# A change to a kernel

A Trainium2 kernel in raw Bass. Each change is traced through the code before it is run; then its result is given, and at the end why.

## The inputs

The reference program's inputs, by name, type and shape:

~~~text
L0_attn_a_x: float32 [4, 512, 128]
L0_attn_a_in_proj_w: float32 [256, 128]
L0_attn_a_conv_w: float32 [128, 8]
L0_attn_a_conv_b: float32 [128]
L0_attn_a_x_proj_w: float32 [40, 128]
L0_attn_a_dt_proj_w: float32 [128, 8]
L0_attn_a_dt_proj_b: float32 [128]
L0_attn_a_A_log: float32 [128, 16]
L0_attn_a_D_param: float32 [128]
L0_attn_a_out_proj_w: float32 [128, 128]
L0_attn_a_ln1_g: float32 [128]
L0_attn_a_ln1_b: float32 [128]
L0_attn_a_ln2_g: float32 [128]
L0_attn_a_ln2_b: float32 [128]
L0_attn_a_w1: float32 [512, 128]
L0_attn_a_b1: float32 [512]
L0_attn_a_w2: float32 [128, 512]
L0_attn_a_b2: float32 [128]
L0_attn_b_ln1_g: float32 [128]
L0_attn_b_ln1_b: float32 [128]
L0_attn_b_Wqkv: float32 [128, 384]
L0_attn_b_bqkv: float32 [384]
L0_attn_b_Wo: float32 [128, 128]
L0_attn_b_bo: float32 [128]
L0_attn_b_ln2_g: float32 [128]
L0_attn_b_ln2_b: float32 [128]
L0_attn_b_W1: float32 [128, 512]
L0_attn_b_b1: float32 [512]
L0_attn_b_W2: float32 [512, 128]
L0_attn_b_b2: float32 [128]
L0_ffn_gate_w: float32 [128, 24]
L0_ffn_gate_b: float32 [24]
L0_ffn_w1: float32 [24, 128, 512]
L0_ffn_b1: float32 [24, 512]
L0_ffn_w2: float32 [24, 512, 128]
L0_ffn_b2: float32 [24, 128]
~~~

## The kernel

This version passes the check below. Parts that the changes do not touch are left out, as marked.

~~~python
from contextlib import ExitStack
import numpy as np
import concourse.bass as bass
from concourse import mybir
P = 128
D = 128
NB = 4
T = 512
TT = T // P
NT = NB * TT
NS = 16
NCONV = 8
RANK = 8
FF = 512
FB = FF // P
NE = 24
# ... lines 17 to 19 left out
NH = 16
HD = 8
# ... lines 22 to 32 left out
LEAD = 4
# ... lines 34 to 40 left out
AX_X = mybir.AxisListType.X
class Core:
    def __init__(self, nc, ctx, io, out):
        self.nc, self.ctx, self.io, self.out = nc, ctx, io, out
        self.bank = ctx.enter_context(nc.psum_tensor("bank", [P, 8, T], F32))
# ... lines 46 to 49 left out
        self.ident = self.sb("ident", [P, P])
        self.identb = self.sb("identb", [P, P], BF16)
# ... lines 52 to 68 left out
    def sb(self, name, shape, dt=F32, ctx=None):
        return (ctx or self.ctx).enter_context(self.nc.sbuf_tensor(name, shape, dt))
    def sem(self, name, ctx=None):
        return (ctx or self.ctx).enter_context(self.nc.semaphore(name))
    def tiles(self, k):
        return self.bank[:, k, :].rearrange("p (t n) -> p t n", n=P)
class Stage:
    def __init__(self, core, tag):
        self.core, self.tag, self.ctx = core, tag, ExitStack()
        self.leading, self.sems = [], []
    def sb(self, name, shape, dt=F32):
        return self.core.sb(f"{self.tag}_{name}", shape, dt, self.ctx)
    def sem(self, name):
        s = self.core.sem(f"{self.tag}_{name}", self.ctx)
        self.sems.append(s)
        return s
# ... lines 85 to 106 left out
        self.st, self.tag = st, tag
    def sb(self, name, shape, dt=F32):
        return self.st.sb(f"{self.tag}_{name}", shape, dt)
    def sem(self, name):
        return self.st.sem(f"{self.tag}_{name}")
# ... lines 112 to 114 left out
    def __init__(self, st, name, of=None):
# ... lines 116 to 121 left out
        self.shift = st.sb(name + "_shift", [P, NT])
# ... lines 123 to 126 left out
        self.shift_ready = st.sem(name + "_shift_ready")
# ... lines 128 to 130 left out
def norm_stats(v, ln, src, b):
    tiles = range(b * TT, b * TT + TT)
# ... lines 133 to 162 left out
def keep_busy(pe, core, f, n, ident=None):
# ... lines 164 to 166 left out
def combine(v, core, added, b, layer):
    tiles = range(b * TT, b * TT + TT)
# ... lines 169 to 175 left out
class Experts:
    def __init__(self, core, st, layer, ln_in, room, banks=(2, 3)):
        self.core, self.layer, self.ln_in = core, layer, ln_in
        self.T_BANK, self.R_BANK = banks
        st = self.st = st.part(f"e{layer}")
        sb, sem, lead = st.sb, st.sem, st.lead
# ... lines 182 to 190 left out
        self.ones = sb("ones", [SLOT_TILES, P])
# ... lines 192 to 226 left out
        self.turned, self.xT_ready, self.score_ready, self.score_biased = \
# ... lines 228 to 252 left out
    def load_tables(self, sp):
        e, io = self, self.core.io
        sp.dma_start(e.gate_w[:], io["gate_w"]).then_inc(e.gate_in, 16)
        sp.dma_start(e.gate_b[:], io["gate_b"].partition_broadcast(P)).then_inc(e.gate_in, 16)
        for dst, name in ((e.iota_e, "iota_e"), (e.base_e, "base_e")):
            sp.dma_start(dst[:], io[name].partition_broadcast(P)).then_inc(e.tables_in, 16)
        for dst, name in ((e.below, "below"), (e.onesb, "onesb"), (e.spare, "spare"), (e.partition, "partition"),
                          (e.offset, "offset"), (e.ones, "ones")):
# ... lines 261 to 266 left out
        e, core = self, self.core
# ... lines 268 to 290 left out
    def send(self, g, b, k, tiles=range(TT)):
# ... lines 292 to 304 left out
        e, core = self, self.core
# ... lines 306 to 318 left out
        e, core = self, self.core
# ... lines 320 to 382 left out
        e, core, X, XF = self, self.core, self.core.X, self.core.XN
        bank, layer = core.bank, e.layer
# ... lines 385 to 455 left out
        e, core = self, self.core
# ... lines 457 to 464 left out
    def grade(self, pe, b):
        e, core = self, self.core
        pe.wait_ge(e.xT_ready, LEAD + b + 1)
        pe.wait_ge(e.place_ready, LEAD + b)
        for t in range(TT):
            mm = pe.matmul(core.bank[:, e.R_BANK, t * NE:t * NE + NE], e.xT[:, b % 2, t * P:t * P + P], e.gate_w[:],
                           start=True, stop=True)
        mm.then_inc(e.score_ready, 1)
    def rank(self, pe, b):
# ... lines 474 to 478 left out
        for t in range(1, TT):
            pe.matmul(out[:, t * NE:], e.onesb[:], flat(e.memberb[:, p, 0:TT - t, :]), start=False, stop=False,
                      skip_group_check=True)
# ... lines 482 to 485 left out
        pe.matmul(out.rearrange("p (t e) -> p t e", e=NE), e.onesb[:], e.carry[:, b, :].unsqueeze(1).to_broadcast([P, TT, NE]),
                  start=False, stop=True, skip_group_check=True).then_inc(e.rank_ready, 1)
    def tensor(self, pe):
        e, core = self, self.core
        bank = core.bank
# ... lines 491 to 502 left out
        def step(j, q):
            if e.has(j, 0, False):
                pe.wait_ge(core.slot_in[q], e.gathered + (j // AHEAD) * 16 + 16)
                pe.wait_ge(e.xsT_ready, LEAD + j - 1)
                pe.transpose(core.tiles(q % 2)[:, 0, :], e.xs[:, q, 0:D], core.ident[:]).then_inc(e.slot_turned, 1)
            if e.has(j, 1, False):
# ... lines 509 to 512 left out
                for f in range(FB):
                    mm = pe.matmul(core.tiles(2 + mp)[:, f, :], e.w1b[:, (q + 3) % 4, f * P:f * P + P],
                                   e.xsT[:, mp, :], start=True, stop=True)
                mm.then_inc(e.mm1_done, 1)
            if e.has(j, 2, False):
# ... lines 518 to 521 left out
                for f in range(FB):
                    mm = pe.matmul(core.tiles(4 + mp)[:, 0, :], e.hid[:, mp, f * P:f * P + P],
                                   core.w2all[:, bass.ds(x, 1), f, :].rearrange("p a n -> p (a n)"), start=(f == 0), stop=(f == FB - 1))
                mm.then_inc(e.mm2_done, 1)
        for j in range(SLOT_TILES + 2):
            step(j, j % AHEAD)
def mamba(core, st):
    nc, io, bank, X = core.nc, core.io, core.bank, core.X
# ... lines 530 to 537 left out
    w1 = st.sb("w1", [P, FF])
    b1 = st.sb("b1", [P, FB])
# ... lines 540 to 569 left out
    YZ = DX
# ... lines 571 to 578 left out
    a_exp, a_ready = st.sem("a_exp"), st.sem("a_ready")
# ... lines 580 to 599 left out
    with nc.Block() as block:
        W_LOADS = 11
        @block.sync
        def _(sp):
            def load_x(b):
                sp.dma_start(X[:, b * TT:b * TT + TT, :], io["x"][b].rearrange("(t p) d -> p t d", p=P)).then_inc(x_in[b], 16)
            load_x(0)
            sp.dma_start(core.ident[:], io["ident"]).then_inc(core.consts_in, 16)
            load_x(1)
            sp.dma_start(vec[:], io["vec_a"]).then_inc(vec_in, 16)
            sp.dma_start(convw[:], io["conv_w"]).then_inc(vec_in, 16)
            sp.dma_start(win[:], io["in_proj_t"]).then_inc(win_in, 16)
            load_x(2)
            load_x(3)
            sp.dma_start(pick_s[:], io["pick"]).then_inc(pick_in, 16)
            sp.dma_start(a_neg[:], io["a_log"]).then_inc(alog_in, 16)
            sp.dma_start(wx[:, 0:RANK], io["x_proj_t"][:, 0:RANK]).then_inc(w_in, 16)
            for r in range(3):
                sp.dma_start(wx[:, RANK + 32 * r:RANK + 32 * r + 32],
                             io["x_proj_t"][:, RANK:RANK + 32]).then_inc(w_in, 16)
            sp.dma_start(wdt[:], io["dt_proj_t"]).then_inc(w_in, 16)
            sp.dma_start(wout[:], io["out_proj_t"]).then_inc(w_in, 16)
            sp.dma_start(w1[:], io["a_w1_t"]).then_inc(w_in, 16)
            sp.dma_start(b1[:], io["a_b1_t"]).then_inc(w_in, 16)
            sp.dma_start(w2[:], io["a_w2_t"].rearrange("(f p) n -> p f n", p=P)).then_inc(w_in, 16)
            sp.dma_start(b2[:], io["a_b2"].partition_broadcast(P)).then_inc(w_in, 16)
            sp.dma_start(core.identb[:], io["identb"]).then_inc(w_in, 16)
            for x in range(0, NE, LOAD_EXPERTS):
                sp.dma_start(core.w1all[:, x:x + LOAD_EXPERTS, :],
                             io["e_w1"][x:x + LOAD_EXPERTS].rearrange("e d f -> d e f")).then_inc(core.experts_in, 16)
# ... lines 630 to 643 left out
        def _(g):
# ... lines 645 to 653 left out
            for k in range(NB * NS):
                if on_pool(k + 2):
                    g.wait_ge(b_copied, pool_drives(k + 3))
                    g.tensor_tensor(dbx[3], dbx[3], DX[:, (k + 2) // NS, :],
                                    ALU.mult).then_inc(pool_dbx_ready, 1)
# ... lines 659 to 661 left out
                g.tensor_tensor(hc[:, k % 4, :], h[:, k % 2, :], c_sb[:, k % 2, :], ALU.mult).then_inc(hc_ready, 1)
# ... lines 663 to 665 left out
            g.wait_ge(w_in, 16 * W_LOADS)
# ... lines 667 to 699 left out
        def _(act):
# ... lines 701 to 703 left out
            def turned(b):
# ... lines 705 to 736 left out
            act.wait_ge(w_in, 16 * W_LOADS)
# ... lines 738 to 747 left out
            act.wait_ge(a_ready, 1)
# ... lines 749 to 764 left out
            def bend(b):
                act.wait_ge(ffn_ready, LEAD + b - 1)
                for f in range(FB):
                    act.wait_ge(h1_ready, LEAD + FB * b + f + 1)
                    act.activation(hT[b % 2][:, f, :], bank[:, 4 + f, :], ACT.Relu,
                                   bias=b1[:, f:f + 1]).then_inc(h1_relu, 1)
# ... lines 771 to 784 left out
        def _(v):
# ... lines 786 to 793 left out
            for j in range(PE_TAPS):
                v.tensor_scalar(taps[:, j, :], core.ident[:], convw[:, j:j + 1], None, ALU.mult).then_inc(taps_ready, 1)
            v.tensor_scalar(dskip[:], core.ident[:], vec[:, DSKIP:DSKIP + 1], None, ALU.mult).then_inc(taps_ready, 1)
# ... lines 797 to 811 left out
            def split(b):
# ... lines 813 to 817 left out
                v.tensor_tensor(rest[:], bank[0:96, 3, :], BC[:, b, :], ALU.subtract).then_inc(split_step, 1)
# ... lines 819 to 822 left out
                v.tensor_tensor(BC[64:96, b, :], rest[64:96, :], mid[64:96, :], ALU.subtract).then_inc(bc_split, 1)
# ... lines 824 to 837 left out
            v.tensor_scalar(a_neg[:], a_neg[:], -1.0, None, ALU.mult).then_inc(a_ready, 1)
# ... lines 839 to 842 left out
            v.scalar_tensor_tensor(out=EXPV, in0=DX[:], scalar=1.0, in1=EXPV,
                                   op0=ALU.subtract, op1=ALU.subtract).then_inc(delta_step, 1)
            v.wait_ge(delta_step, 1)
            v.wait_ge(relu_ready, LEAD + NB)
            v.tensor_tensor(RELU, RELU, EXPV, ALU.subtract).then_inc(delta_step, 1)
# ... lines 848 to 852 left out
            v.tensor_tensor(DX[:], DELTA[:], XC[:], ALU.mult).then_inc(dx_ready, 1)
            v.wait_ge(dx_ready, 1)
            def drive(k):
                v.wait_ge(b_ready, LEAD + k + 1)
                v.wait_ge(h_ready, LEAD + k - 3)
                v.tensor_tensor(dbx[k % 4], bank[:, 4 + k % 2, :], DX[:, k // NS, :], ALU.mult).then_inc(dbx_ready, 1)
            def scan(k):
# ... lines 860 to 865 left out
                v.tensor_tensor_scan(h[:, k % 2, :], decay[:, k % 2, :], dbx[k % 4],
                                     0.0, ALU.mult, ALU.add).then_inc(h_ready, 1)
            def gate(b):
                v.wait_ge(hc_summed, LEAD + NS * b + NS)
                v.tensor_tensor(YZ[:, b, :], bank[:, b % 2, :], SZ[:, b, :], ALU.mult).then_inc(yz_ready, 1)
# ... lines 871 to 920 left out
        def _(pe):
# ... lines 922 to 933 left out
            def convolve(b):
                pe.wait_ge(xpad_ready, LEAD + b + 1)
                pe.wait_ge(late_done, LEAD + b - 1)
                for j in range(PE_TAPS):
                    mm = pe.matmul(bank[:, b % 2, :], taps[:, j, :], xpad[b % 2][:, j:j + T],
                                   start=(j == 0), stop=(j == PE_TAPS - 1))
                mm.then_inc(conv_ready, 1)
# ... lines 941 to 961 left out
            pe.wait_ge(w_in, 16 * W_LOADS)
# ... lines 963 to 1005 left out
            for b in range(NB):
                pe.wait_ge(yz_ready, b + 1)
                for t in range(TT):
                    mm = pe.matmul(core.tiles(4 + b)[:, t, :], YZ[:, b, t * P:t * P + P], wout[:], start=True, stop=True)
                mm.then_inc(proj_ready, 1)
# ... lines 1011 to 1024 left out
            def feed_forward(b, tiles=range(TT)):
# ... lines 1026 to 1028 left out
                for t in tiles:
                    for f in range(FB):
                        mm = pe.matmul(core.tiles(p)[:, t, :], hT[p][:, f, t * P:t * P + P], w2[:, f, :],
                                       start=(f == 0), stop=(f == FB - 1))
                if TT - 1 in tiles:
                    mm.then_inc(ffn_ready, 1)
# ... lines 1035 to 1062 left out
def attention(core, st):
    nc, io, bank, X = core.nc, core.io, core.bank, core.X
    UNITS = NB * NH // 4
    ROWS = 6 * HD
# ... lines 1067 to 1069 left out
    SCALE = 1.0 / float(np.sqrt(HD))
    ROT, UN_BANK = (7, 3), (0, 1, 2, 1)
    stacks = nc.dram_tensor("stacks", (2, NB, NH, ROWS, T), BF16).ap()
# ... lines 1073 to 1079 left out
    wo = st.sb("wo", [P, D])
    bo, b2 = st.sb("bo", [P, D]), st.sb("b2", [P, D])
    w1, b1 = st.sb("w1", [P, FF]), st.sb("b1", [P, FB])
    w2 = st.sb("w2", [P, FB, D])
    hide = st.sb("hide", [P, 2, 2, P], BF16)
# ... lines 1085 to 1088 left out
    turned = st.sb("turned", [P, 2, T])
    uT = [turned[:, p, :] for p in range(2)]
    front = st.sb("front", [P, 5 * T])
    qk = front[:, 3 * T:].rearrange("p (x n) -> p x n", n=T)
    tabs = st.sb("tabs", [P, NE * D])
    hT = [core.work[:, NB * p:NB * p + NB, :] for p in range(2)]
# ... lines 1095 to 1105 stand in the diff
    token_major = lambda x: x.rearrange("p b (t d) -> p (b t) d", d=D)
    oT = turned[:, 0, :]
    rsum = st.sb("rsum", [P, TT, 4])
    XA = V
    spaces = [tabs[:, 0:4 * T].bitcast(BF16).rearrange("p (s n) -> p s n", n=T), hT[0][:].rearrange("p f n -> p (f n)").bitcast(BF16)
              .rearrange("p (s n) -> p s n", n=T)]
    QS, KS = ([spaces[q // 2][:, 4 * (q % 2) + 2 * x:4 * (q % 2) + 2 * x + 2, :] for q in range(4)] for x in range(2))
    parts = [front[:, 0:3 * T].bitcast(BF16).rearrange("p (i n) -> p i n", n=T), hT[0][:].rearrange("p f n -> p (f n)").bitcast(BF16)
# ... lines 1114 to 1120 stand in the diff
    un_turned, uT_ready, q_ready, k_ready = map(st.lead, ("un_turned", "uT_ready", "q_ready", "k_ready"))
    qk_ready, rot_ready, v_ready, v_kept = map(st.lead, ("qk_ready", "rot_ready", "v_ready", "v_kept"))
# ... lines 1123 to 1129 stand in the diff
    shift_hi, shift_ready = st.lead("shift_hi"), st.lead("shift_ready")
    shift_turned, low_ready = st.lead("shift_turned"), st.lead("low_ready")
    av_done = [st.lead(f"av_done{n}") for n in range(3)]
    oT_ready, oT_turned, rsum_ready, a_ready = map(st.lead, ("oT_ready", "oT_turned", "rsum_ready", "a_ready"))
    at_turned, aT_ready, proj_ready, xa_ready, xa_added = map(st.sem, ("at_turned", "aT_ready", "proj_ready", "xa_ready", "xa_added"))
    xa_turned, xaT_ready, h1_ready, h1_gelu = map(st.lead, ("xa_turned", "xaT_ready", "h1_ready", "h1_gelu"))
    ffn_ready, x_done, bias_added = st.lead("ffn_ready"), st.lead("x_done"), st.sem("bias_added")
    part_copied, rest_ready = [st.sem(f"part_copied{n}") for n in range(2)], st.sem("rest_ready")
# ... lines 1138 to 1144 stand in the diff
    pair_of = lambda u, n: (ROUNDS[len(PEAKS) * u + n], ROUNDS[len(PEAKS) * u + n] + 1)
    group = lambda a, n=ROWS: slice(64 * a, 64 * a + n)
    scores_of = lambda q, k: FIRST + 2 * ((q + k) % 2)
    def sweep(eng, prepare, step):
        prepare()
        for q in range(4):
            step(q, 0, q, 2, first=(q == 0))
        with eng.Fori(1, UNITS // 4 - 1) as i:
            for q in range(4):
                step(i * 4 + q, i, q, 2)
        for q in range(4):
# ... lines 1156 to 1162 stand in the diff
    room = dict(scratch=spare, w1b=spare, rows1=front[:, 0:NT * ROW], xT=turn_odd[:].rearrange("p a n -> p (a n)"), b2all=tabs[:],
                xs=v_tiles[:, 0:AHEAD * ROW], hid=v_tiles[:, AHEAD * ROW:], ysb=plain[:, 0:4 * D], xsT=plain[:, 4 * D:6 * D])
# ... lines 1165 to 1169 left out
    A_BANK, P_BANK, X_BANK = (0, 0, 0, 1), (1, 1, 1, 1), (0, 1, 0, 1)
    with nc.Block() as block:
        @block.sync
        def _(sp):
            for dst, name in ((vec, "vec_b"), (wqkv, "wqkv")):
                sp.dma_start(dst[:], io[name]).then_inc(qkv_in, 16)
# ... lines 1176 to 1183 stand in the diff
            sp.dma_start(w2[:], io["b_w2"].rearrange("(f p) n -> p f n", p=P)).then_inc(w_in, 16)
            e.load_tables(sp)
# ... lines 1186 to 1196 left out
            def load(u, q):
                for x, S in ((0, QS), (1, KS)):
                    src = flat[x, bass.ds(u * 4, 4)].rearrange("(a s) r n -> a r s n", a=2)
                    for a in range(2):
                        sp.dma_start(S[q][64 * a:64 * a + ROWS, :, :], src[a]).then_inc(unit_in[q], 16)
# ... lines 1202 to 1209 stand in the diff
            for x in range(2):
                for p in range(2):
# ... lines 1212 to 1222 stand in the diff
        @block.gpsimd
        def _(g):
            def times_cos(b):
# ... lines 1226 to 1228 left out
                for x in range(2):
                    g.wait_ge(rope_ready, LEAD + 2 * b + x - 3)
                    g.tensor_tensor(side[b % 2][:, x, :], qk[:, x, :], cos[:], ALU.mult).then_inc(cos_ready, 1)
# ... lines 1232 to 1240 left out
            norm_pool(g, core, ln_0, 1)
            times_cos(3)
# ... lines 1243 to 1249 stand in the diff
                g.memset(va[p][:, :, :, HD:HD + 1], 1.0).then_inc(va_set, 1)
            g.wait_ge(va_set, 4)
# ... lines 1252 to 1266 left out
            g.wait_ge(w_in, 16 * W_LOADS)
# ... lines 1268 to 1297 left out
            g.wait_ge(av_done[2], LEAD + UNITS - 2)
# ... lines 1299 to 1332 left out
        def _(act):
# ... lines 1334 to 1356 left out
            def keep_v(b):
                act.wait_ge(v_ready, LEAD + b + 1)
                act.activation(V[:, b * TT:b * TT + TT, :], core.tiles(6), ACT.Identity).then_inc(v_kept, 1)
# ... lines 1360 to 1387 left out
            def keep_shift(u, p):
                act.wait_ge(shift_turned, LEAD + u + 1)
                act.activation(low[p][:], low_turned, ACT.Identity).then_inc(low_ready, 1)
            def keep_output(u):
                act.wait_ge(av_done[2], LEAD + u + 1)
                act.wait_ge(oT_turned, LEAD + u)
                act.activation(oT[:], bank[:, 7, :], ACT.Identity).then_inc(oT_ready, 1)
# ... lines 1395 to 1401 left out
            def prepare():
                keep_shift(0, 0)
            def step(u, i, q, more, first=False):
                for k in range(STEPS):
                    act.wait_ge(scored, LEAD + STEPS * u + k + 1)
# ... lines 1407 to 1420 stand in the diff
            act.wait_ge(w_in, 16 * W_LOADS)
            def bend(b):
                act.wait_ge(ffn_ready, LEAD + b - 1)
                for f in range(FB):
                    act.wait_ge(h1_ready, LEAD + FB * b + f + 1)
                    act.activation(hT[b % 2][:, f, :], bank[:, H_BANK[f], :], ACT.Gelu,
                                   bias=b1[:, f:f + 1]).then_inc(h1_gelu, 1)
# ... lines 1428 to 1439 left out
        def _(v):
# ... lines 1441 to 1444 left out
            def times_sin(b):
                for x in range(2):
# ... lines 1447 to 1449 left out
                    v.tensor_tensor(turnedqk[b % 2][:, x, :], core.bank[:, ROT[x], :], sin[:], ALU.mult).then_inc(sin_ready, 1)
# ... lines 1451 to 1456 left out
            def take_first(b):
                for x in range(2):
                    t = turnedqk[b % 2][:, x, :]
                    v.wait_ge(part_copied[0], 2 * b + x + 1)
                    v.tensor_tensor(t, t, part[b % 2][x][0], ALU.subtract).then_inc(rest_ready, 1)
            def take_second(b):
                for x in range(2):
# ... lines 1464 to 1477 stand in the diff
            v.wait_ge(rope_in, 16 * 3)
            times_sin(0)
# ... lines 1480 to 1483 left out
                rotate(b)
                take_second(b - 1)
# ... lines 1486 to 1516 stand in the diff
                                .rearrange("p t (h d) -> p t h d", d=HD), o[:, :, :, 0:HD],
                                rsum[:].unsqueeze(3).to_broadcast([P, TT, 4, HD]), ALU.mult).then_inc(a_ready, 1)
            def add_skip(b):
# ... lines 1520 to 1523 left out
                v.tensor_tensor(XA[:, t, :], core.tiles(P_BANK[b]), XB[:, t, :], ALU.add).then_inc(xa_ready, 1)
# ... lines 1525 to 1527 left out
            def scale_xa(b):
                v.wait_ge(ln_2.mean_var_ready, b * TT + TT)
                v.wait_ge(ln_2.rstd_ready, b + 1)
                for t in range(TT):
                    i = b * TT + t
                    v.tensor_scalar(UN2[b][:, t, :], XA[:, i, :], ln_2.mv[:, i, 0:1], ln_2.rs[:, i:i + 1],
# ... lines 1534 to 1546 stand in the diff
                if more == 0:
# ... lines 1548 to 1555 stand in the diff
                    scale_xa(0)
# ... lines 1557 to 1564 stand in the diff
            def finish(b):
                v.wait_ge(xa_added, b + 1)
                v.wait_ge(ffn_ready, LEAD + b + 1)
                v.tensor_tensor(X[:, b * TT:b * TT + TT, :], X[:, b * TT:b * TT + TT, :], core.tiles(b % 2),
# ... lines 1569 to 1589 left out
        def _(pe):
            def turn_un(b):
                pe.wait_ge(ln_1.normed, b * TT + TT)
                for t in range(TT):
                    tr = pe.transpose(core.tiles(UN_BANK[b])[:, t, :], UN[:, b * TT + t, :], core.ident[:])
# ... lines 1595 to 1598 left out
            for b in range(NB):
# ... lines 1600 to 1606 left out
                for t in range(TT):
                    mm = pe.matmul(core.tiles(6)[:, t, :], uT[b % 2][:, t * P:t * P + P], wqkv[:, 2 * D:],
                                   start=True, stop=True)
                mm.then_inc(v_ready, 1)
# ... lines 1611 to 1614 left out
                for x in range(2):
                    pe.wait_ge(sin_ready, LEAD + 2 * b + x - 1)
                    pe.wait_ge(qk_ready, LEAD + 2 * b + x + 1)
# ... lines 1618 to 1627 stand in the diff
                    for h in range(2):
# ... lines 1629 to 1652 stand in the diff
                first_peaks(0, 0)
                pe.wait_ge(qk_ready, LEAD + 2 * NB)
                pe.wait_ge(sin_ready, LEAD + 2 * NB)
                pe.wait_ge(v_kept, LEAD + NB)
                for n in range(1, len(PEAKS)):
                    first_peaks(0, n)
                    keep_busy(pe, core, 7, 1, core.identb)
                pe.wait_ge(unit_in[1], 64)
                first_peaks(1, 0)
                turn_shift(0, 0)
                for n in range(1, len(PEAKS)):
                    first_peaks(1, n)
                    if n < 3:
                        keep_busy(pe, core, 7, 1, core.identb)
# ... lines 1667 to 1677 stand in the diff
                pe.wait_ge(exp_ready, LEAD + STEPS * u + k - 1)
                if k < 2:
                    mm = score(q, f, k, 0, 0)
                elif k < 4:
                    score(q, f, k - 2, 3, 0)
                    mm = score(q, f, k - 2, 1, P)
                else:
                    score(q, f, 0, 2, 0)
                    mm = score(q, f, 1, 2, 2 * P)
                mm.then_inc(scored, 1)
            def outputs(p, kt):
                w = T - kt * P
                for j in range(4):
                    a, s = j // 2, j % 2
                    k, col = ((s, 0), (2 + s, P), (4, 2 * P * s), (2 + s, 0))[kt]
                    mm = pe.matmul(bank[32 * j:32 * j + 32, 7, kt * P:], va[p][:, kt, j, :], prob[k][:, a, col:col + w],
                                   start=(kt == 0), stop=(kt == 2), skip_group_check=True)
                return mm
            def last_outputs(u, p):
                pe.wait_ge(cleared, LEAD + STEPS * u + 5)
                outputs(p, 2).then_inc(av_done[2], 1)
# ... lines 1699 to 1705 stand in the diff
                    pe.wait_ge(peak_read, LEAD + NP * UNITS)
                pe.wait_ge(a_ready, LEAD + 4 * b + 4)
                pe.wait_ge(aT_ready, b)
                for t in range(TT):
                    tr = pe.transpose(core.tiles(A_BANK[b])[:, t, :], A[:, b * TT + t, :], core.ident[:])
                tr.then_inc(at_turned, 1)
            def project_a(b):
                pe.wait_ge(aT_ready, b + 1)
                pe.wait_ge(xa_ready, b)
                for t in range(TT):
                    mm = pe.matmul(core.tiles(P_BANK[b])[:, t, :], aT[b][:, t * P:t * P + P], wo[:], start=True, stop=True)
                mm.then_inc(proj_ready, 1)
            def turn_xa(b):
# ... lines 1719 to 1722 left out
                for t in range(TT):
                    tr = pe.transpose(core.tiles(X_BANK[b])[:, t, :], UN2[b][:, t, :], core.ident[:])
# ... lines 1725 to 1771 stand in the diff
                for f in range(FB):
                    pe.wait_ge(h1_gelu, LEAD + FB * b + f - FB + 1)
                    pe.matmul(bank[:, H_BANK[f], :], w1[:, f * P:f * P + P], row(UT, b),
                              start=True, stop=True).then_inc(h1_ready, 1)
            def feed_forward(b, tiles=range(TT)):
# ... lines 1777 to 1779 left out
                for t in tiles:
                    for f in range(FB):
                        mm = pe.matmul(core.tiles(p)[:, t, :], hT[p][:, f, t * P:t * P + P], w2[:, f, :],
                                       start=(f == 0), stop=(f == FB - 1))
                if TT - 1 in tiles:
                    mm.then_inc(ffn_ready, 1)
            early, late = range(TT // 2), range(TT // 2, TT)
            last_outputs(UNITS - 1, 1)
            hidden(0)
            pe.wait_ge(a_ready, LEAD + UNITS - 1)
            turn_output(UNITS - 1)
# ... lines 1791 to 1818 left out
def build(nc, io, out):
    with ExitStack() as ctx:
        core = Core(nc, ctx, io, out)
        st = Stage(core, "m")
# ... lines 1823 to 1825 left out
        st = Stage(core, "t")
        with st.ctx:
            attention(core, st)
def constants():
    bf16 = mybir.dt.np(BF16)
    line = lambda x: np.ascontiguousarray(x, dtype=np.float32).reshape(-1)
    tile = np.arange(SLOT_TILES)
    inverse = (np.float32(1.0) / np.float32(10000.0) ** (np.arange(0, HD, 2, dtype=np.float32) / np.float32(HD))).astype(np.float32)
    angle = np.tile(np.arange(T, dtype=np.float32)[None, :] * np.tile(inverse, 2)[:, None], (NH, 1))
    swap = np.zeros((HD, HD), np.float32)
    for d in range(HD // 2):
        swap[d + HD // 2, d] = -1.0
# ... lines 1838 to 1851 stand in the diff
                numbers=(P * np.arange(TOPK * NT)[None, :] + np.arange(P)[:, None]).astype(np.float32),
                partition=np.arange(P, dtype=np.float32)[:, None],
                spare=(P * (TOPK * NT + np.arange(SLOT_TILES))[None, :] + np.arange(P)[:, None]).astype(np.float32),
                below=np.triu(np.ones((P, P)), 1).astype(bf16),
                onesb=np.ones((P, P), bf16))
def layout(i):
    a = {k: np.asarray(v) for k, v in i.items()}
    A, B, E = "L0_attn_a_", "L0_attn_b_", "L0_ffn_"
    col = lambda x: x.reshape(-1, P).T
    return dict(
        x=a[A + "x"], in_proj_t=a[A + "in_proj_w"].T, conv_w=a[A + "conv_w"],
        vec_a=np.stack([a[A + n] for n in ("ln1_g", "ln1_b", "conv_b", "dt_proj_b", "D_param", "ln2_g", "ln2_b")], 1),
        x_proj_t=a[A + "x_proj_w"].T, dt_proj_t=a[A + "dt_proj_w"].T, a_log=a[A + "A_log"],
        out_proj_t=a[A + "out_proj_w"].T, a_w1_t=a[A + "w1"].T, a_b1_t=col(a[A + "b1"]),
        a_w2_t=a[A + "w2"].T, a_b2=a[A + "b2"],
        vec_b=np.stack([a[B + n] for n in ("ln1_g", "ln1_b", "ln2_g", "ln2_b")] +
                       [a[B + "bqkv"][0:D], a[B + "bqkv"][D:2 * D]], 1),
        wqkv=a[B + "Wqkv"], bv=a[B + "bqkv"][2 * D:], wo=a[B + "Wo"], bo=a[B + "bo"],
        b_w1=a[B + "W1"], b_b1_t=col(a[B + "b1"]), b_w2=a[B + "W2"], b_b2=a[B + "b2"],
        gate_w=a[E + "gate_w"], gate_b=a[E + "gate_b"], e_w1=a[E + "w1"], e_w2=a[E + "w2"],
        e_b1_t=a[E + "b1"].reshape(NE * FB, P).T, e_b2=a[E + "b2"].reshape(-1),
    )
def kernel(**inputs):
# ... lines 1875 to 1877 left out
    arrays = {k: np.ascontiguousarray(v) for k, v in {**layout(inputs), **constants()}.items()}
    io = {k: nc.dram_tensor(f"in_{k}", v.shape, mybir.dt.from_np(v.dtype), kind="ExternalInput").ap()
# ... lines 1880 to 1884 left out
~~~

## The check

Each version is built for the chip and then run in the instruction-level simulator with its race detector on. The run must end, and the outputs must be finite and agree with the reference within bounds. A version can fail by a data race, a semaphore race, a deadlock, NaN or inf, wrong values, a read of memory that it has not written, or a refusal by the build. The simulator fills memory that was never written with NaN and refuses most reads of bytes that still belong to an earlier tile.

## Change 1, to the kernel above

~~~diff
--- before.py
+++ after.py
@@ -1095,11 +1095,11 @@
     ropes = A[:].rearrange("p (b t) d -> p b (t d)", t=TT)
     side, turnedqk = ([x[:, 2 * i:2 * i + 2, :] for x in (ropes, hT[1])] for i in range(2))
     va = [tabs[:, (4 + p) * T:(5 + p) * T].rearrange("p (t h c) -> p t h c", h=4, c=32) for p in range(2)]
-    peak = [st.sb(f"peak{p}", [P, TT, 2, 2]) for p in range(2)]
-    shift = [st.sb(f"shift{p}", [P, TT, 2, 64], BF16) for p in range(2)]
-    low = [turned[:, 1, p * T // 2:(p + 1) * T // 2].bitcast(BF16) for p in range(2)]
-    low_turned = bank[:, 6, 0:T // 2].bitcast(BF16)
-    spread = st.sb("spread", [P, 4, P], BF16)
+    peak = [st.sb(f"peak{p}", [P, 2, 2, TT]) for p in range(2)]
+    shift = [st.sb(f"shift{p}", [P, 2, 2, 2, TT], BF16) for p in range(2)]
+    SHIFTS = 8 * TT
+    low = [st.sb(f"low{p}", [SHIFTS, P], BF16) for p in range(2)]
+    low_turned = bank[0:SHIFTS, 6, T - P // 2:].bitcast(BF16)
     UN = core.UN
     un_halves = UN[:].rearrange("p t d -> p (t d)").rearrange("p (k a n) -> p k a n", k=2, a=2)
     prob = [un_halves[:, 0], un_halves[:, 1], hT[1][:, 0:2, :], hT[1][:, 2:4, :], turn_odd[:]]
@@ -1114,7 +1114,7 @@
              .rearrange("p (i n) -> p i n", n=T)]
     part = [[[parts[p][:, 3 * x + i, :] for i in range(3)] for x in range(2)] for p in range(2)]
     qkv_in, rope_in, w_in = st.sem("qkv_in"), st.sem("rope_in"), st.sem("w_in")
-    low_set, va_set = st.sem("low_set"), st.sem("va_set")
+    va_set = st.sem("va_set")
     ln_0, ln_2, ln_next = (Norm(st, n) for n in ("ln_0", "ln_2", "ln_next"))
     ln_1 = Norm(st, "ln_1", of=ln_0)
     added = [st.sem("first_added"), st.sem("second_added")]
@@ -1123,7 +1123,8 @@
     cos_ready, sin_ready, rope_ready = map(st.lead, ("cos_ready", "sin_ready", "rope_ready"))
     part_ready = [st.sem(f"part_ready{x}") for x in range(2)]
     part_out = [[st.sem(f"part_out{x}_{p}") for p in range(2)] for x in range(2)]
-    unit_in = [st.sem(f"unit_in{q}") for q in range(4)]
+    unit_in, shift_in = ([st.sem(f"{n}{q}") for q in range(4)] for n in ("unit_in", "shift_in"))
+    ends_in = st.sem("ends_in")
     va_ready = st.lead("va_ready")
     peak_scored, peak_read = st.lead("peak_scored"), st.lead("peak_read")
     scored, exp_ready, cleared = map(st.lead, ("scored", "exp_ready", "cleared"))
@@ -1138,7 +1139,11 @@
     PEAKS = [(3, (0,)), (3, (1,)), (2, (0,)), (2, (1,)), (1, (0, 1)), (0, (0, 1))]
     NP = 2 * len(PEAKS)
     STEPS = 5
-    ACROSS, FIRST, LAST = (0, 1), 2, 4
+    FIRST, LAST = 2, 4
+    HALVES = ((0, 1), (0, 0), (2, 0), (1, 1), (1, 0), (2, 1), (4, 0), (4, 1), (3, 0), (5, 1), (5, 0), (3, 1))
+    home = lambda n, a: 6 if n in (2, 3) else a
+    homes = [home(*x) for x in HALVES]
+    freed_by = lambda i: max(j for j in range(i - NP, i) if homes[j] == homes[i])
     ROUNDS = (0, 2, 4, 0, 2, 4, 0, 2, 4, 2, 4, 0)
     read_before = lambda r: max([i + 1 for i in range(r) if ROUNDS[i] == ROUNDS[r]], default=0)
     read_of = lambda f: max(i + 1 for i in range(len(ROUNDS)) if ROUNDS[i] == f)
@@ -1156,7 +1161,7 @@
             step(UNITS - 4 + q, UNITS // 4 - 1, q, min(2, 3 - q))
     def after(i, q, n):
         return i + (q + n) // 4, (q + n) % 4
-    W_LOADS = 8
+    W_LOADS = 7
     UT = A[:].rearrange("p (b t) d -> p b (t d)", t=TT)
     plain = A[:].rearrange("p t d -> p (t d)")
     spare = UN[:].rearrange("p t d -> p (t d)")
@@ -1176,8 +1181,7 @@
             sp.dma_start(bv[:], io["bv"].partition_broadcast(P)).then_inc(qkv_in, 16)
             for dst, name in ((rot, "rot"), (cos, "cos"), (sin, "sin")):
                 sp.dma_start(dst[:], io[name]).then_inc(rope_in, 16)
-            for dst, name in ((hide, "hide"), (spread, "spread"),
-                              (wo, "wo"), (w1, "b_w1"), (b1, "b_b1_t")):
+            for dst, name in ((hide, "hide"), (wo, "wo"), (w1, "b_w1"), (b1, "b_b1_t")):
                 sp.dma_start(dst[:], io[name]).then_inc(w_in, 16)
             for dst, name in ((bo, "bo"), (b2, "b_b2")):
                 sp.dma_start(dst[:], io[name].partition_broadcast(P)).then_inc(w_in, 16)
@@ -1202,8 +1206,20 @@
             keep(0, 0)
             for x in range(2):
                 sp.wait_ge(part_out[x][0], 16 * PLACED)
+            def load_ends(q):
+                for a in range(2):
+                    sp.dma_start(KS[q][64 * a + ROWS:64 * a + ROWS + 2, :, :], io["ends"]).then_inc(ends_in, 16)
+            def load_shift(u, q):
+                sp.wait_ge(low_ready, LEAD + u + 1)
+                for a in range(2):
+                    for h in range(2):
+                        r = 64 * a + ROWS + h
+                        sp.dma_start(QS[q][r:r + 1, :, :].rearrange("r s (t n) -> (r s t) n", n=P),
+                                     low[q % 2][16 * a + 8 * h:16 * a + 8 * h + 8, :]).then_inc(shift_in[q], 16)
             load(0, 0)
             load(1, 1)
+            load_ends(0)
+            load_ends(1)
             keep(1, 1)
             keep(2, 0)
             keep(3, 1)
@@ -1212,11 +1228,17 @@
                     sp.wait_ge(part_out[x][p], 16 * PLACED * 2)
             load(2, 2)
             load(3, 3)
+            load_ends(2)
+            load_ends(3)
+            load_shift(0, 0)
             with sp.Fori(0, UNITS // 4 - 1) as i:
                 for q in range(4):
                     u = i * 4 + q
+                    load_shift(u + 1, (q + 1) % 4)
                     sp.wait_ge(scored, LEAD + STEPS * u + STEPS)
                     load(u + 4, q)
+            for q in range(1, 4):
+                load_shift(UNITS - 4 + q, q)
             sp.wait_ge(xa_turned, LEAD + NB)
             e.load_bias(sp)
             e.sync(sp)
@@ -1243,7 +1265,6 @@
             norm_pool(g, core, ln_0, 2)
             norm_pool(g, core, ln_0, 3)
             for p in range(2):
-                g.memset(shift[p][:], 0.0).then_inc(low_set, 1)
                 g.memset(va[p][:], 0.0).then_inc(va_set, 1)
             g.wait_ge(va_set, 2)
             for p in range(2):
@@ -1407,14 +1428,14 @@
                     act.wait_ge(av_done[k // 2], LEAD + u)
                     f = scores_of(q, k)
                     act.activation(prob[k], bank[:, f:f + 2, :], ACT.Exp, scale=SCALE).then_inc(exp_ready, 1)
-                    if k == 1 and not first:
+                    if k == 0 and not first:
                         keep_output(u - 1)
+                    if k == 1 and more:
+                        keep_shift(u + 1, 1 - q % 2)
                     if more == 1 and k % 2 == 0:
                         turned_a(k // 2)
                     if more == 0 and k in (1, 3, 4):
                         turned_xa((1, 3, 4).index(k))
-                if more:
-                    keep_shift(u + 1, 1 - q % 2)
             sweep(act, prepare, step)
             keep_output(UNITS - 1)
             act.preload_act_table(ACT.Gelu)
@@ -1464,14 +1485,20 @@
                     v.wait_ge(part_copied[1], 2 * b + x + 1)
                     v.tensor_tensor(part[b % 2][x][2], turnedqk[b % 2][:, x, :], part[b % 2][x][1],
                                     ALU.subtract).then_inc(part_ready[x], 1)
-            def read_peaks(u, p, n, across=ACROSS):
+            def read_half(p, n, a, f):
                 qt, ss = PEAKS[n]
                 w = (qt + 1) * P
+                v.tensor_reduce(peak[p][:, a, ss[0]:ss[-1] + 1, qt],
+                                bank[:, f, 0:len(ss) * w].rearrange("p (j n) -> p j n", n=w),
+                                AX_X, ALU.max).then_inc(peak_read, 1)
+            def read_first(u, n):
                 for a in range(2):
                     v.wait_ge(peak_scored, LEAD + NP * u + 2 * n + a + 1)
-                    v.tensor_reduce(peak[p][:, qt, a, ss[0]:ss[-1] + 1],
-                                    bank[:, across[a], 0:len(ss) * w].rearrange("p (j n) -> p j n", n=w),
-                                    AX_X, ALU.max).then_inc(peak_read, 1)
+                    read_half(u, n, a, pair_of(u, n)[a])
+            def read_peaks(u, p, halves):
+                for i in halves:
+                    v.wait_ge(peak_scored, LEAD + NP * u + i + 1)
+                    read_half(p, *HALVES[i], homes[i])
             for b in range(NB):
                 join(b)
             v.wait_ge(qkv_in, 16 * 3)
@@ -1486,31 +1513,32 @@
             times_sin(NB - 1)
             take_first(NB - 2)
             rotate(NB - 1)
-            read_peaks(0, 0, 0, pair_of(0, 0))
+            read_first(0, 0)
             take_second(NB - 2)
-            read_peaks(0, 0, 1, pair_of(0, 1))
+            read_first(0, 1)
             take_first(NB - 1)
-            read_peaks(0, 0, 2, pair_of(0, 2))
+            read_first(0, 2)
             take_second(NB - 1)
-            v.wait_ge(low_set, 2)
             def split_peaks(u, p):
                 v.wait_ge(peak_read, LEAD + NP * u + NP)
                 apart(v, core)
-                v.tensor_scalar(shift[p][:, :, :, 0:2], peak[p][:], -1.0, None, ALU.mult).then_inc(shift_hi, 1)
+                v.tensor_scalar(shift[p][:, :, 0, :, :], peak[p][:], -1.0, None, ALU.mult).then_inc(shift_hi, 1)
                 v.wait_ge(shift_hi, LEAD + u + 1)
                 apart(v, core)
-                v.scalar_tensor_tensor(out=shift[p][:, :, :, 32:34], in0=peak[p][:], scalar=-1.0,
-                                       in1=shift[p][:, :, :, 0:2], op0=ALU.mult, op1=ALU.subtract).then_inc(shift_ready, 1)
+                v.scalar_tensor_tensor(out=shift[p][:, :, 1, :, :], in0=peak[p][:], scalar=-1.0,
+                                       in1=shift[p][:, :, 0, :, :], op0=ALU.mult, op1=ALU.subtract).then_inc(shift_ready, 1)
             def prepare():
                 for n in range(3, len(PEAKS)):
-                    read_peaks(0, 0, n, pair_of(0, n))
+                    read_first(0, n)
                 split_peaks(0, 0)
                 for n in range(len(PEAKS)):
-                    read_peaks(1, 1, n, pair_of(1, n))
-            def normalise(u):
+                    read_first(1, n)
+            def normalise(u, coming=None):
                 v.wait_ge(oT_turned, LEAD + u + 1)
-                o = core.tiles(6).rearrange("p t (h c) -> p t h c", c=32)
+                o = core.tiles(7).rearrange("p t (h c) -> p t h c", c=32)
                 v.reciprocal(rsum[:], o[:, :, :, HD]).then_inc(rsum_ready, 1)
+                if coming:
+                    read_peaks(*coming)
                 v.wait_ge(rsum_ready, LEAD + u + 1)
                 apart(v, core)
                 v.tensor_tensor(A[:, bass.ds(u // 4 * TT, TT), bass.ds(u % 4 * 32, 32)]
@@ -1534,13 +1562,10 @@
                                     ALU.subtract, ALU.mult).then_inc(ln_2.normed, 1)
             def step(u, i, q, more, first=False):
                 p = q % 2
-                if more > 1:
-                    read_peaks(u + 2, p, 0)
                 if more:
                     split_peaks(u + 1, 1 - p)
                 if more > 1:
-                    for n in range(1, 4):
-                        read_peaks(u + 2, p, n)
+                    read_peaks(u + 2, p, range(5))
                 if more == 1:
                     add_skip(0)
                     measure_xa(0)
@@ -1548,8 +1573,11 @@
                     add_skip(2)
                     measure_xa(2)
                     scale_xa(1)
-                if not first:
-                    normalise(u - 1)
+                between = (u + 2, p, range(5, 6)) if more > 1 else None
+                if first:
+                    read_peaks(*between)
+                else:
+                    normalise(u - 1, between)
                 if more == 1:
                     add_skip(1)
                     measure_xa(1)
@@ -1557,8 +1585,7 @@
                 if more == 0:
                     scale_xa(2)
                 if more > 1:
-                    for n in range(4, len(PEAKS)):
-                        read_peaks(u + 2, p, n)
+                    read_peaks(u + 2, p, range(6, NP))
             sweep(v, prepare, step)
             normalise(UNITS - 1)
             e.number_rows(v)
@@ -1618,10 +1645,10 @@
                     pe.matmul(bank[:, ROT[x], :], rot[:], qk[:, x, :], start=True, stop=True).then_inc(rot_ready, 1)
             pe.wait_ge(w_in, 16 * W_LOADS)
             pe.wait_ge(uT_ready, LEAD + NB)
-            def cross(u, q, n, a, across):
+            def cross(q, n, a, f):
                 qt, ss = PEAKS[n]
                 w = (qt + 1) * P
-                out = [bank[:, across[a], i * w:i * w + w] for i in range(len(ss))]
+                out = [bank[:, f, i * w:i * w + w] for i in range(len(ss))]
                 for i, s in enumerate(ss):
                     pe.matmul(out[i], QS[q][group(a), s, qt * P:qt * P + P], KS[q][group(a), s, 0:w],
                               start=True, stop=False, skip_group_check=True)
@@ -1629,24 +1656,19 @@
                         mm = pe.matmul(out[i][:, qt * P:], hide[group(a, 64), 0, h, :], hide[group(a, 64), 1, h, :],
                                        start=False, stop=(h == 1), skip_group_check=True)
                 mm.then_inc(peak_scored, 1)
-            def peaks(u, q, n):
-                for a in range(2):
-                    pe.wait_ge(peak_read, LEAD + NP * u + 2 * n - 1 + a)
-                    cross(u, q, n, a, ACROSS)
+            def peaks(u, q, i):
+                pe.wait_ge(peak_read, LEAD + NP * u + freed_by(i) + 1)
+                cross(q, *HALVES[i], homes[i])
             def first_peaks(u, n):
                 seen = read_before(len(PEAKS) * u + n)
                 for a in range(2):
                     if seen:
                         pe.wait_ge(peak_read, LEAD + 2 * seen - 1 + a)
-                    cross(u, u, n, a, pair_of(u, n))
+                    cross(u, n, a, pair_of(u, n)[a])
             def turn_shift(u, p):
                 pe.wait_ge(shift_ready, LEAD + u + 1)
-                pe.wait_ge(a_ready, LEAD + u - 1)
                 apart(pe, core)
-                for t in range(TT):
-                    mm = pe.transpose(low_turned[:, t * P:t * P + P], shift[p][:, t, :, :].rearrange("p a n -> p (a n)"),
-                                      core.identb[:])
-                mm.then_inc(shift_turned, 1)
+                pe.transpose(low_turned, shift[p][:].rearrange("p a h s t -> p (a h s t)"), core.identb[:]).then_inc(shift_turned, 1)
             def prepare():
                 keep_busy(pe, core, 2, 4)
                 pe.wait_ge(unit_in[0], 64)
@@ -1667,11 +1689,8 @@
             def score(q, f, s, kt, col):
                 w = T - kt * P
                 for a in range(2):
-                    pe.matmul(bank[:, f + a, col:col + w], KS[q][group(a), s, kt * P:kt * P + P],
-                              QS[q][group(a), s, kt * P:], start=True, stop=False, skip_group_check=True)
-                for a in range(2):
-                    mm = pe.matmul(bank[:, f + a, col:col + w], spread[group(a, 34), 2 * a + s, :],
-                                   low[q % 2][group(a, 34), kt * P:], start=False, stop=True, skip_group_check=True)
+                    mm = pe.matmul(bank[:, f + a, col:col + w], KS[q][group(a, ROWS + 2), s, kt * P:kt * P + P],
+                                   QS[q][group(a, ROWS + 2), s, kt * P:], start=True, stop=True, skip_group_check=True)
                 return mm
             def scores(u, q, k):
                 f = scores_of(q, k)
@@ -1699,7 +1718,7 @@
             def turn_output(u):
                 pe.wait_ge(oT_ready, LEAD + u + 1)
                 for t in range(TT):
-                    mm = pe.transpose(core.tiles(6)[:, t, :], oT[:, t * P:t * P + P], core.ident[:])
+                    mm = pe.transpose(core.tiles(7)[:, t, :], oT[:, t * P:t * P + P], core.ident[:])
                 mm.then_inc(oT_turned, 1)
             def turn_a(b):
                 if b == 0:
@@ -1725,47 +1744,57 @@
                 tr.then_inc(xa_turned, 1)
             def step(u, i, q, more, first=False):
                 p, (i2, q2) = q % 2, after(i, q, 2)
-                def coming_peaks(n):
+                def coming_peaks(*halves):
                     if more > 1:
-                        peaks(u + 2, q2, n)
-                    elif more == 1 and n < 5:
+                        for i in halves:
+                            peaks(u + 2, q2, i)
+                def tail(n):
+                    if more == 1 and n < 5:
                         (turn_a, project_a)[n % 2](n // 2)
                     elif more == 0 and n == 0:
                         project_a(2)
                     elif more == 0 and n in (1, 2, 5):
                         turn_xa((1, 2, 5).index(n))
-                pe.wait_ge(low_ready, LEAD + u + 1)
-                if first:
-                    pe.wait_ge(peak_read, LEAD + 2 * read_of(FIRST))
-                scores(u, q, 0)
                 if more > 1:
                     pe.wait_ge(unit_in[q2], 64 * (i2 + 1))
+                if first:
+                    pe.wait_ge(ends_in, 16 * 8)
+                    pe.wait_ge(peak_read, LEAD + 2 * NP)
                 coming_peaks(0)
-                if first:
-                    pe.wait_ge(peak_read, LEAD + 2 * read_of(LAST))
-                scores(u, q, 1)
+                pe.wait_ge(shift_in[q], 64 * (i + 1))
+                scores(u, q, 0)
+                tail(0)
+                coming_peaks(1)
                 if not first:
                     last_outputs(u - 1, 1 - p)
-                coming_peaks(1)
+                tail(1)
+                coming_peaks(2, 3)
+                scores(u, q, 1)
+                coming_peaks(4)
+                if more:
+                    turn_shift(u + 1, 1 - p)
+                if not first:
+                    turn_output(u - 1)
+                coming_peaks(5)
                 scores(u, q, 2)
+                tail(2)
+                coming_peaks(6, 7)
                 scores(u, q, 3)
-                coming_peaks(2)
+                coming_peaks(8)
                 pe.wait_ge(va_ready, LEAD + u + 1)
                 pe.wait_ge(cleared, LEAD + STEPS * u + 2)
                 if not first:
-                    pe.wait_ge(oT_ready, LEAD + u)
+                    pe.wait_ge(a_ready, LEAD + u)
                 outputs(p, 0).then_inc(av_done[0], 1)
-                coming_peaks(3)
-                if not first:
-                    turn_output(u - 1)
+                tail(3)
+                coming_peaks(9)
                 scores(u, q, 4)
-                coming_peaks(4)
+                tail(4)
+                coming_peaks(10, 11)
                 pe.wait_ge(cleared, LEAD + STEPS * u + 4)
                 outputs(p, 1)
-                if more:
-                    turn_shift(u + 1, 1 - p)
                 outputs(p, 3).then_inc(av_done[1], 1)
-                coming_peaks(5)
+                tail(5)
             sweep(pe, prepare, step)
             def hidden(b):
                 pe.wait_ge(xaT_ready, LEAD + b + 1)
@@ -1838,14 +1867,11 @@
         swap[d, d + HD // 2] = 1.0
     later = np.triu(np.full((P, P), FAR, np.float32), 1)
     eye = np.eye(P, dtype=np.float32)
-    spread = np.zeros((P, 4, P), np.float32)
-    for j in range(4):
-        spread[[64 * (j // 2) + j % 2, 64 * (j // 2) + 32 + j % 2], j, :] = 1.0
     split = lambda x: np.tile(x.reshape(2, 64, P).transpose(1, 0, 2), (2, 1, 1))
     hide = np.stack([split(eye), split(later)], 1)
     return dict(cos=np.cos(angle), sin=np.sin(angle), rot=np.kron(np.eye(NH, dtype=np.float32), swap),
                 hide=hide.astype(bf16),
-                spread=spread.astype(bf16), ident=eye, identb=eye.astype(bf16),
+                ends=np.ones((2, 2, T), bf16), ident=eye, identb=eye.astype(bf16),
                 pick=np.tile(np.eye(32, dtype=np.float32), (3, 1)),
                 iota_e=line(np.arange(NE)), base_e=line(REGION * np.arange(NE)), ones=np.ones((SLOT_TILES, P), np.float32),
                 offset=np.stack([0 * tile, P * tile, -P * tile], 1).astype(np.float32),
~~~

### Trace

1. Hunks in order:
- `peak`, `shift`, `low`, `low_turned` are reshaped. `low` becomes its own [32, 128] bf16 tile, and `low_turned` becomes partitions 0-31, bank 6, fp32 columns 448-511. `spread` goes.
- `low_set` goes; `shift_in[0..3]` and `ends_in` come.
- `HALVES`, `homes`, `freed_by` replace `ACROSS`; peaks now live in banks 0, 1, 6.
- `W_LOADS` goes 8 to 7, and the `spread` load goes.
- sync: `load_ends` writes K rows 48-49 and 112-113; `load_shift` writes the same Q rows.
- gpsimd: the `shift` memset goes.
- ACT: `keep_output` moves to k=0 and `keep_shift` to k=1.
- DVE: `read_half`, `read_first`, `read_peaks`, the split layout; `normalise` reads bank 7.
- PE: `peaks`, one-transpose `turn_shift`, one-matmul `score`, `turn_output` into bank 7, a new `step` order.
- constants: `ends` replaces `spread`.

2. Load counts. `w_in` gets hide, wo, w1, b1 (4), bo, b2 (2), w2 (1): 7, matching `W_LOADS = 7`. `ends_in` gets 4 slots x 2 = 8, matching `16 * 8`. `shift_in[q]` gets four DMAs, 64 per unit, matching `64 * (i + 1)`. These close.

3. Shift layout. `shift[p]` flattens as a*16 + h*8 + s*4 + t, 32 columns. The transpose gives [32, 128]. `low[q % 2][16 * a + 8 * h: +8]` is (s, t) by n; the destination row has 2 x 512 elements, viewed as 8 x 128. With K rows of ones, the 50-row product adds high and low parts for each query. Both `ends` and its slice are [2, 2, 512]. Values close. The destination view folds a single partition into an eight-entry leading dim stepping 128 elements; the Trainium skill's DMA page says the partition comes from dim 0. How the builder lowers a one-partition view is not printed, so this stays a small doubt.

4. Are the new Q rows overwritten under a reader? Slot q rows 48-49 are read by `scores(u, q, *)` only, since `cross` uses `group(a)`, 48 rows. For u=4, `load_shift(4, 0)` is in iteration 3, after iteration 0 waited `scored >= LEAD + 5`. Closed. The loop issues shifts 1 to 12, then 13, 14, 15 follow, and 0 comes before.

5. Is `low[p]` reused too early? `keep_shift(u+2)` runs in step u+1 after score 1, which PE issues after `shift_in` for units u and u+1. Closed. `shift[p]` and `peak[p]` are rewritten only after `peak_scored` values that PE posts after the old transpose. Closed. `low` no longer aliases `turned`, and `oT` is guarded by `oT_turned`.

6. Peak banks. homes = [1,0,6,1,0,6,0,1,6,1,0,6]. `freed_by(0)` = -3, so the wait is 12u - 2: ten reads of the previous unit, half 9 included. `freed_by(5)` = 2, wait 12u + 3. `freed_by(8)` = 5, wait 12u + 6. `freed_by(11)` = 8. The first step waits `peak_read >= LEAD + 24`, all reads of units 0 and 1. Within the peak family each home is ordered. Every (qt, s, a) is covered once.

7. Deadlock in a middle step, u=5. PE: half 0, score 0, half 1, `last_outputs(4)`, halves 2 and 3, score 1, half 4, `turn_shift(6)`, `turn_output(4)`, half 5. DVE: `split_peaks(6)`, reads 0-4, then the `oT_turned` wait, reciprocal, read 5, multiply. ACT: exp 0, `keep_output(4)` once `av_done[2]` is posted, exp 1, `keep_shift(6)`. Half 8 needs read 5, which needs only `turn_output(4)` and half 5. `outputs(p, 0)` waits `a_ready >= LEAD + 5`, the end of `normalise(4)`. No cycle.

8. The tail. u=14: `turn_a(0)`, then `last_outputs(13)`, then `project_a(0)`, whose `aT_ready` comes from ACT k=0 after `keep_output(13)`. `add_skip(0)` frees DVE for `normalise(13)`, and `outputs` follows. u=15: `project_a(2)` needs ACT step 14's k=4 only. The cycle closes nowhere.

9. Bank 7. `turn_output` waits `oT_ready`, so ACT has finished with bank 7; the next `outputs(p, 0)` waits `a_ready`, so DVE has. Closed. The final `turn_output(UNITS - 1)` has the same guard; `H_BANK` is in left-out lines.

10. Bank 6 has two families: peak halves 2, 5, 8, 11 in columns 0-383, and `low_turned` in columns 448-511. Bytes are disjoint (384 < 448). Is the bank ordered too? The Trainium skill's PSUM page says two engines on one bank and 32-partition quadrant collide even at disjoint columns, reads against reads included.

11. First pair: DVE reads half 2 from bank 6 on all partitions, while PE issues `turn_shift(u+1)` into partitions 0-31. PE's last peak wait before it is `freed_by(4)` = 1, count 12(u+2)+2: halves 0 and 1 only. `turn_shift` waits only `shift_ready`, posted before DVE's reads 0-4. The old wait on `a_ready` is gone. Read 2 needs count 3, so nothing orders the pair.

12. Second pair: ACT `keep_shift(u+1)` reads bank 6 quadrant 0 after exp 1. PE goes on to `turn_output(u-1)`, needing only the k=0 `keep_output`, then half 5, waiting read 2. No `low_ready` wait stands before half 5, so its matmuls write bank 6 during the ACT read. DVE's read of half 5 against ACT's copy is also unordered. These recur in steps with more == 2, apart from step 0, where `turn_output` is absent but the same waits are missing.

13. Accumulation bits: the transpose clears bank bits in quadrant 0, but each `cross` group is finished before it in PE order. Values are not harmed that way.

14. Counts, layouts, waits and progress close. The remaining fault is bank 6, shared by PE, DVE and ACT with no order between them, though no byte is shared. If the detector judges by bank, it meets this in the first steps; if by bytes alone, the version would pass. The forecast is a PSUM bank conflict, with moderate confidence.

Verdict before the run: it fails with a data race (chance of passing: 42 in 100).

### Result

The version was refused by the build.

~~~text
AssertionError: Cannot rearrange SBTensorHandle or PSumTensorHandle across different partitions
  line 1857, in build: attention(core, st)
  line 1177, in attention: @block.sync
  line 1233, in _: load_shift(0, 0)
  line 1217, in load_shift: sp.dma_start(QS[q][r:r + 1, :, :].rearrange("r s (t n) -> (r s t) n", n=P),
~~~

## Trying a fix

The message comes from building `load_shift(0, 0)`: the destination view `rearrange("r s (t n) -> (r s t) n", n=P)` may not regroup an on-chip tensor across partitions. `QS[q][r:r + 1, :, :]` is one partition holding 2 x 512 elements, and the view puts its `s` and `t` into the leading dim with `r`, giving 8 x 128. Only dim 0 names partitions, and here it would be stepping 128 elements inside one. Step 3 left this open as a small doubt. The change added the line. A repair has to move eight source partitions into eight column blocks of one row without grouping the partition axis of either on-chip side. One copy per block does that: source row 16a + 8h + c goes to plane c // TT, columns from (c % TT) * P. Each unit then has 2 x 2 x 8 = 32 copies, so the wait must count 512 instead of 64. No other printed added line folds a partition into another dim.

~~~diff
--- before.py
+++ after.py
@@ -1215,6 +1215,8 @@
                     for h in range(2):
                         r = 64 * a + ROWS + h
-                        sp.dma_start(QS[q][r:r + 1, :, :].rearrange("r s (t n) -> (r s t) n", n=P),
-                                     low[q % 2][16 * a + 8 * h:16 * a + 8 * h + 8, :]).then_inc(shift_in[q], 16)
+                        for c in range(2 * TT):
+                            y, n = 16 * a + 8 * h + c, c % TT * P
+                            sp.dma_start(QS[q][r:r + 1, c // TT, n:n + P],
+                                         low[q % 2][y:y + 1, :]).then_inc(shift_in[q], 16)
             load(0, 0)
             load(1, 1)
@@ -1762,5 +1764,5 @@
                     pe.wait_ge(peak_read, LEAD + 2 * NP)
                 coming_peaks(0)
-                pe.wait_ge(shift_in[q], 64 * (i + 1))
+                pe.wait_ge(shift_in[q], 512 * (i + 1))
                 scores(u, q, 0)
                 tail(0)
~~~

Both sides of each copy are now one partition by 128 elements, so no view crosses partitions. The count is 512 per unit and slot, 2048 in all for each `shift_in[q]`, and PE waits for all of a unit's copies. No SBUF is added. The larger risk is a fault hidden by the refusal: bank 6 is still shared by PE, DVE and ACT at disjoint columns, which fails if the detector judges by bank. Chance of passing: 57 in 100.

The patched version failed with a data race.

~~~text
PsumBankConflict: PSUM bank conflict (core 0): PE WRITE(bank) and the earlier DVE READ(bank) both use PSUM bank 6, partitions 0-31, and nothing orders them: the earlier instruction is DVE instruction #788 and engine PE is only synchronized with DVE instructions through #787. Two engines may not access one 2048-byte PSUM bank within the same 32-partition quadrant at the same time, reads included and whether or not their bytes overlap (here partitions 0-127 on DVE and 0-31 on PE): the bank is one single-ported RAM per partition and the hardware does not arbitrate. On trn2 the NEFF runs to completion and NRT reports TRAINIUM_NC_ERROR_TYPE_PSUM_COLLISION (NRT_EXEC_COMPLETED_WITH_ERR, code 1004), a colliding read can return corrupted data and a colliding Activation or DVE write is mostly dropped; measured for every pairing of a PE write, an Activation read or write and a DVE read or write in one block, clean across quadrants and across banks. Order the two with a semaphore wait, or put them on different banks. (neuron-cc's scheduler fences such pairs, in a pass concourse does not run; Til
~~~

### A second try, on top of the first

The run shows the first fault gone: the build finished, and the bank conflict that it hid now shows. The message names a PE write to partitions 0-31 of bank 6 after DVE's read #788 over partitions 0-127. That is steps 10 and 11: likely half 2's read against the transpose in `turn_shift`. PE's last peak wait before it, for half 4, counts 12(u+2)+2 reads, while half 2's read is number 12(u+2)+3. The transpose needs that count when `more > 1`; at `more == 1`, `shift_ready` already follows every read. The slip recurs in step 12: half 5 is written with no wait for `keep_shift(u + 1)`, which posts `low_ready` at LEAD + u + 2. Waiting for that before half 5 also orders DVE's read of half 5 after ACT's copy. Half 2 of a step follows the preceding copy through `shift_in`.

~~~diff
--- before.py
+++ after.py
@@ -1774,8 +1774,12 @@
                 scores(u, q, 1)
                 coming_peaks(4)
+                if more > 1:
+                    pe.wait_ge(peak_read, LEAD + NP * (u + 2) + 3)
                 if more:
                     turn_shift(u + 1, 1 - p)
                 if not first:
                     turn_output(u - 1)
+                if more > 1:
+                    pe.wait_ge(low_ready, LEAD + u + 2)
                 coming_peaks(5)
                 scores(u, q, 2)
~~~

Bank 6 now passes in turn: DVE's read of half 2, the transpose, ACT's copy, then half 5. DVE reaches read 2 without needing the transpose, and ACT's copy needs only score 1, `keep_output` and the transpose, all issued before the new `low_ready` wait, so no cycle forms. Both counters rise in order on one engine. What remains is a conflict or wrong value elsewhere, as in the tail or in left-out lines of banks 0, 1 and 7. Chance of passing: 77 in 100.

The patched version passed the check.

The last run confirms both patches together; the patched version was not run on a chip. They cure the faults. The two new waits are each the order that bank 6 lacked, but no run tested the `low_ready` wait alone. Given up are the four-copy load, now 32 copies per unit, and the freedom of the transpose and of half 5, with the PE work behind them, to run beside DVE's read and ACT's copy.

## Why change 1 failed

The deciding rule is the builder's own: a rearrange of a raw SBUF or PSUM tensor (an SBTensorHandle or PSumTensorHandle) may not group the partition axis with others, even where that axis has length 1. The Trainium skill's SBUF and DMA pages agree in part: partitions come from dim 0 alone. Before the change `low` was a matmul operand and no copy reshaped it.

The second fault rests on the PSUM page's rule of one engine at a time per bank and quadrant. Earlier, peaks stayed out of bank 6 during the sweep, and the transpose waited on `a_ready`.

On a chip. The build refuses this version, so no program exists and nothing reaches a chip.

The trace in hindsight. Step 3 stood on the failing line and left it: "How the builder lowers a one-partition view is not printed, so this stays a small doubt." It had already cited dim 0 for partitions, but it did not settle whether such a view can be built. The pattern itself shows the fault: `(r s t)` puts `r` in a group, while the SBUF and PSUM rearranges printed in the passing kernel keep `p` alone in front, as in `"p a n -> p (a n)"`. Step 14 then never ranked a build refusal, which comes before any race. Its "The remaining fault is bank 6" is false, and so is its claim that the version would pass under a detector that judges by bytes alone, since the build refuses it either way.

Steps 10 and 11 were right, and the first patched version showed it: the detector judges by bank and quadrant. The pairs in step 12 follow from the same reading of the waits, but no run met them alone. The patched version orders both places. Step 12 is wrong to except step 0: the missing `turn_output` orders nothing, so its pairs are unordered there too.

Step 8 says that `project_a(2)` needs only ACT's k=4 of step 14, but its `pe.wait_ge(xa_ready, b)` needs `add_skip(1)` from DVE's step 14 as well; that work comes before step 15, so still no cycle forms.

To carry over. When a change adds a rearrange to an SBUF or PSUM operand, check that the partition axis stays alone in first place, even when the slice holds one partition; regroup on the DRAM side or copy row by row. When two uses come to share a PSUM bank, order any two accesses by different engines that touch the same 32-partition quadrant of it, even where no byte is shared.
